# Reworked first-attention value product and output evacuation, with a new software-pipeline order and new weight-load slots

A Trainium2 kernel in raw Bass, reviewed for correctness before it was run.

## The reference

~~~python
import numpy as np
import jax
import jax.numpy as jnp
def _softmax(x, axis=-1):
    return jax.nn.softmax(x, axis=axis)
def _gelu(x):
    return jax.nn.gelu(x, approximate=True)
def _silu(x):
    return jax.nn.silu(x)
def _sigmoid(x):
    return jax.nn.sigmoid(x)
def _layernorm(x, axis=-1, eps=1e-05):
    m = jnp.mean(x, axis=axis, keepdims=True)
    v = jnp.var(x, axis=axis, keepdims=True)
    return (x - m) / jnp.sqrt(v + eps)
def _scatter_add(tgt, idx, src, axis=0):
    return tgt.at[idx].add(src)
def _segment_sum(src, seg, n):
    return jax.ops.segment_sum(src, seg, n)
kernel_name = 'mk_adaln_ffn_d1_seqx_r8_82b808'
def setup_inputs(seed: int=0):
    np.random.seed(seed)
    _w = jnp.asarray
    def _rec_inputs():
        import jax
        import jax.numpy as jnp
        _rk = jax.random.key(seed)
        x = -0.0003929 + 0.9999 * jax.random.normal(jax.random.fold_in(_rk, 1), (128, 32, 256), jnp.float32)
        _lenS = 32 - jax.random.randint(jax.random.fold_in(_rk, 7), (128,), 0, max(1, 32 // 4) + 1, jnp.int32)
        _lenS2 = 32 - jax.random.randint(jax.random.fold_in(_rk, 8), (128,), 0, max(1, 32 // 4) + 1, jnp.int32)
        cond_2048 = 0.00782532 + 1.00527 * jax.random.normal(jax.random.fold_in(_rk, 11), (128, 256), jnp.float32)
        return (x, cond_2048)
    x, cond_2048 = _rec_inputs()
    def _L0_cond_setup():
        import jax, jax.numpy as jnp
        import numpy as np
        HEADS = 16
        EPS = 1e-06
        def _rms_norm(x, g):
            xf = x.astype(jnp.float32)
            y = xf * jax.lax.rsqrt(jnp.mean(xf * xf, axis=-1, keepdims=True) + EPS)
            return y.astype(x.dtype) * g
        key = jax.random.key(seed)
        ks = jax.random.split(key, 6)
        b, n, dim, emb_dim = (4, 256, 256, 256)
        d_head = dim // HEADS
        return {'x': jax.random.normal(ks[0], (b, n, dim), jnp.float32), 'emb': jax.random.normal(ks[1], (b, 1, emb_dim), jnp.float32), 'W_emb': jax.random.normal(ks[2], (emb_dim, 2 * dim), jnp.float32) * emb_dim ** (-0.5), 'b_emb': jnp.zeros((2 * dim,), jnp.float32), 'g_norm': jnp.ones((dim,), jnp.float32), 'W_qkv': jax.random.normal(ks[3], (dim, 3 * dim), jnp.float32) * dim ** (-0.5), 'g_q': jnp.ones((d_head,), jnp.float32), 'g_k': jnp.ones((d_head,), jnp.float32), 'W_out': jax.random.normal(ks[4], (dim, dim), jnp.float32) * dim ** (-0.5)}
    _L0_cond_all = _L0_cond_setup()
    _L0_cond_in = {k: v for k, v in _L0_cond_all.items() if k in ('W_emb', 'b_emb', 'g_norm', 'W_qkv', 'g_q', 'g_k', 'W_out')}
    del _L0_cond_all
    def _L0_ffn_setup():
        import jax, jax.numpy as jnp
        import numpy as np
        B_, S, D = (2, 256, 256)
        F_ = 1024
        R = 16
        H = 16
        HD = D // H
        MOD_SCALE = 0.1
        EPS = 1e-06
        def _rmsnorm(x, w):
            v = jnp.mean(x * x, axis=-1, keepdims=True)
            return x * jax.lax.rsqrt(v + EPS) * w
        def _attention(x, Wq, Wk, Wv, Wo):
            b, s, d = x.shape
            q = (x @ Wq.T).reshape(b, s, H, HD)
            k = (x @ Wk.T).reshape(b, s, H, HD)
            v = (x @ Wv.T).reshape(b, s, H, HD)
            scores = jnp.einsum('bqhd,bkhd->bhqk', q, k) / np.sqrt(HD).astype(np.float32)
            causal = jnp.tril(jnp.ones((s, s), bool))
            scores = jnp.where(causal, scores, jnp.finfo(scores.dtype).min)
            probs = jax.nn.softmax(scores, axis=-1)
            out = jnp.einsum('bhqk,bkhd->bqhd', probs, v).reshape(b, s, d)
            return out @ Wo.T
        key = jax.random.key(seed)
        ks = jax.random.split(key, 12)
        sd = 0.02
        return {'hidden_states': jax.random.normal(ks[0], (B_, S, D), jnp.float32), 'ln1_w': jnp.ones((D,), jnp.float32), 'ln2_w': jnp.ones((D,), jnp.float32), 'Wq': jax.random.normal(ks[1], (D, D), jnp.float32) * sd, 'Wk': jax.random.normal(ks[2], (D, D), jnp.float32) * sd, 'Wv': jax.random.normal(ks[3], (D, D), jnp.float32) * sd, 'Wo': jax.random.normal(ks[4], (D, D), jnp.float32) * sd, 'A': jax.random.normal(ks[5], (D, R), jnp.float32) * (0.01 / np.sqrt(D)), 'B': jax.random.normal(ks[6], (R, F_), jnp.float32) * (0.01 / np.sqrt(R)), 'W_in_base': jax.random.normal(ks[7], (F_, D), jnp.float32) * sd, 'W_up_base': jax.random.normal(ks[8], (F_, D), jnp.float32) * sd, 'W_down': jax.random.normal(ks[9], (D, F_), jnp.float32) * sd}
    _L0_ffn_all = _L0_ffn_setup()
    _L0_ffn_in = {k: v for k, v in _L0_ffn_all.items() if k in ('ln1_w', 'ln2_w', 'Wq', 'Wk', 'Wv', 'Wo', 'A', 'B', 'W_in_base', 'W_up_base', 'W_down')}
    del _L0_ffn_all
    return {'x': x, 'cond_2048': cond_2048, 'L0_cond_W_emb': _L0_cond_in['W_emb'], 'L0_cond_b_emb': _L0_cond_in['b_emb'], 'L0_cond_g_norm': _L0_cond_in['g_norm'], 'L0_cond_W_qkv': _L0_cond_in['W_qkv'], 'L0_cond_g_q': _L0_cond_in['g_q'], 'L0_cond_g_k': _L0_cond_in['g_k'], 'L0_cond_W_out': _L0_cond_in['W_out'], 'L0_ffn_ln1_w': _L0_ffn_in['ln1_w'], 'L0_ffn_ln2_w': _L0_ffn_in['ln2_w'], 'L0_ffn_Wq': _L0_ffn_in['Wq'], 'L0_ffn_Wk': _L0_ffn_in['Wk'], 'L0_ffn_Wv': _L0_ffn_in['Wv'], 'L0_ffn_Wo': _L0_ffn_in['Wo'], 'L0_ffn_A': _L0_ffn_in['A'], 'L0_ffn_B': _L0_ffn_in['B'], 'L0_ffn_W_in_base': _L0_ffn_in['W_in_base'], 'L0_ffn_W_up_base': _L0_ffn_in['W_up_base'], 'L0_ffn_W_down': _L0_ffn_in['W_down']}
def reference(x, cond_2048, L0_cond_W_emb, L0_cond_b_emb, L0_cond_g_norm, L0_cond_W_qkv, L0_cond_g_q, L0_cond_g_k, L0_cond_W_out, L0_ffn_ln1_w, L0_ffn_ln2_w, L0_ffn_Wq, L0_ffn_Wk, L0_ffn_Wv, L0_ffn_Wo, L0_ffn_A, L0_ffn_B, L0_ffn_W_in_base, L0_ffn_W_up_base, L0_ffn_W_down):
    import jax
    import jax.numpy as jnp
    def _L0_cond_ref(x, emb, W_emb, b_emb, g_norm, W_qkv, g_q, g_k, W_out):
        import jax, jax.numpy as jnp
        import numpy as np
        HEADS = 16
        EPS = 1e-06
        def _rms_norm(x, g):
            xf = x.astype(jnp.float32)
            y = xf * jax.lax.rsqrt(jnp.mean(xf * xf, axis=-1, keepdims=True) + EPS)
            return y.astype(x.dtype) * g
        b, n, dim = x.shape
        h = HEADS
        d = dim // h
        scale_shift = emb @ W_emb + b_emb
        scale, shift = jnp.split(scale_shift, 2, axis=-1)
        xn = _rms_norm(x, g_norm) * (1.0 + scale) + shift
        qkv = xn @ W_qkv
        qkv = qkv.reshape(b, n, 3, h, d)
        q, k, v = jnp.moveaxis(qkv, 2, 0)
        q = jnp.swapaxes(q, 1, 2)
        k = jnp.swapaxes(k, 1, 2)
        v = jnp.swapaxes(v, 1, 2)
        q = _rms_norm(q, g_q)
        k = _rms_norm(k, g_k)
        logits = jnp.einsum('bhqd,bhkd->bhqk', q, k) * d ** (-0.5)
        attn = jax.nn.softmax(logits, axis=-1)
        o = jnp.einsum('bhqk,bhkd->bhqd', attn, v)
        o = jnp.swapaxes(o, 1, 2).reshape(b, n, dim)
        return o + o @ W_out
    def _L0_ffn_ref(hidden_states, ln1_w, ln2_w, Wq, Wk, Wv, Wo, A, B, W_in_base, W_up_base, W_down):
        import jax, jax.numpy as jnp
        import numpy as np
        B_, S, D = (2, 256, 256)
        F_ = 1024
        R = 16
        H = 16
        HD = D // H
        MOD_SCALE = 0.1
        EPS = 1e-06
        def _rmsnorm(x, w):
            v = jnp.mean(x * x, axis=-1, keepdims=True)
            return x * jax.lax.rsqrt(v + EPS) * w
        def _attention(x, Wq, Wk, Wv, Wo):
            b, s, d = x.shape
            q = (x @ Wq.T).reshape(b, s, H, HD)
            k = (x @ Wk.T).reshape(b, s, H, HD)
            v = (x @ Wv.T).reshape(b, s, H, HD)
            scores = jnp.einsum('bqhd,bkhd->bhqk', q, k) / np.sqrt(HD).astype(np.float32)
            causal = jnp.tril(jnp.ones((s, s), bool))
            scores = jnp.where(causal, scores, jnp.finfo(scores.dtype).min)
            probs = jax.nn.softmax(scores, axis=-1)
            out = jnp.einsum('bhqk,bkhd->bqhd', probs, v).reshape(b, s, d)
            return out @ Wo.T
        residual = hidden_states
        x = _rmsnorm(hidden_states, ln1_w)
        attn = _attention(x, Wq, Wk, Wv, Wo)
        mod = MOD_SCALE * jnp.tanh(attn @ A)
        h = _rmsnorm(residual, ln2_w)
        gate_pre = h @ W_in_base.T + mod * (h @ A) @ B
        gate = jax.nn.silu(gate_pre)
        up = h @ W_up_base.T
        mlp_out = gate * up @ W_down.T
        return residual + mlp_out
    x = x + _L0_ffn_ref(_L0_cond_ref(x, cond_2048[:, None, :], L0_cond_W_emb, L0_cond_b_emb, L0_cond_g_norm, L0_cond_W_qkv, L0_cond_g_q, L0_cond_g_k, L0_cond_W_out), L0_ffn_ln1_w, L0_ffn_ln2_w, L0_ffn_Wq, L0_ffn_Wk, L0_ffn_Wv, L0_ffn_Wo, L0_ffn_A, L0_ffn_B, L0_ffn_W_in_base, L0_ffn_W_up_base, L0_ffn_W_down)
    return x
_drawn_inputs = setup_inputs
def setup_inputs(seed=0):
    import zlib
    import numpy as np
    out = dict(_drawn_inputs(seed))
    spreads = {'L0_cond_b_emb': (0.0, 0.1),
     'L0_cond_g_norm': (1.0, 0.2),
     'L0_cond_g_q': (1.0, 0.2),
     'L0_cond_g_k': (1.0, 0.2),
     'L0_ffn_ln1_w': (1.0, 0.6),
     'L0_ffn_ln2_w': (1.0, 0.6)}
    factors = {'L0_ffn_Wq': 64.0,
     'L0_ffn_Wk': 64.0,
     'L0_ffn_Wv': 64.0,
     'L0_ffn_Wo': 64.0,
     'L0_ffn_A': 64.0,
     'L0_ffn_B': 64.0,
     'L0_ffn_W_in_base': 2.77,
     'L0_ffn_W_up_base': 2.704,
     'L0_ffn_W_down': 2.74}
    for name, (base, spread) in spreads.items():
        noise = np.random.default_rng([zlib.crc32(name.encode()), seed]).standard_normal(out[name].shape)
        drawn = base * np.exp(spread * noise) if base else spread * noise
        out[name] = jnp.asarray(drawn.astype(out[name].dtype))
    for name, factor in factors.items():
        out[name] = (out[name] * factor).astype(out[name].dtype)
    return out
~~~

## The kernel before

This version passed the check below.

Parts that the change does not touch are left out, as marked.

~~~python
from contextlib import ExitStack
import numpy as np
import concourse.bass as bass
from concourse import mybir
ALU = mybir.AluOpType
ACT = mybir.ActivationFunctionType
F32 = mybir.dt.float32
F32R = mybir.dt.float32r
BF16 = mybir.dt.bfloat16
I32 = mybir.dt.int32
AX_X = mybir.AxisListType.X
P = 128
B, S, D = 128, 32, 256
H, HD = 16, 16
FF, R = 1024, 16
KT = D // P
TB = 2
BLOCK = TB * P
NB = B * S // BLOCK
SEQS = BLOCK // S
FC = FF // P
PAIRS = FC // 2
EPS = 1e-6
RSQRT_GUESS = float(0x5F3759DF)
NEWTON_STEPS = 3
ORDER = [
    ("x_load", 2), ("b_pv0", -1), ("b_v_out1", -1), ("a_shift0", 0), ("b_exp1", -1), ("f_up3", -2),
    ("f_tanh3", -2), ("b_rowsum1", -1), ("a_exp0", 0), ("f_hi2", -2), ("b_pv1", -1), ("b_weigh1", -1),
    ("a_rowsum0", 0), ("a_v", 0), ("f_lo1", -2), ("b_flip1", -1), ("x_norm1", 1), ("f_half3", -2), ("b_pv2", -1),
    ("a_v_out", 0), ("a_weigh0", 0), ("f_down1", -2), ("a_shift1", 0), ("f_lo2", -2), ("f_mul3", -2),
    ("b_pv3", -1), ("a_exp1", 0), ("f_hi3", -2), ("f_down2", -2), ("a_flip0", 0), ("f_lo3", -2), ("m_tanh", -1),
    ("a_rowsum1", 0), ("x_square", 2), ("m_mul", -1), ("a_pv0", 0), ("a_weigh1", 0), ("x_turn", 1), ("m_turn", -1),
    ("a_flip1", 0), ("a_pv1", 0), ("m_out", -1), ("f_gate0", -1), ("a_pv2", 0), ("f_tanh0", -1), ("f_up0", -1),
    ("f_half0", -1), ("x_scale", 1), ("f_mul0", -1), ("a_pv3", 0), ("x_shift", 1), ("f_gate1", -1), ("o_hi", 0),
    ("o_lo", 0), ("x_hi", 1), ("f_tanh1", -1), ("r_mm", 0), ("x_lo", 1), ("f_hi0", -1), ("f_half1", -1),
    ("a_qk1", 1), ("r_square", 0), ("f_down3", -2), ("r_rms", 0), ("a_square1", 1), ("a_qk0", 1), ("f_out", -2),
    ("r_norm1", 0), ("f_up1", -1), ("r_norm0", 0), ("f_store", -2), ("r_load", 0), ("a_sum1", 1), ("a_square0", 1),
    ("a_sum0", 1), ("r_turn", 0), ("f_mul1", -1), ("f_gate2", -1), ("r_hi", 0), ("r_lo", 0), ("r_add", 0),
    ("b_k", 0), ("f_tanh2", -1), ("a_rms", 1), ("a_copy1", 1), ("b_q", 0), ("b_k_out0", 0), ("b_k_out1", 0),
    ("f_up2", -1), ("b_q_out", 0), ("f_half2", -1), ("a_scale1", 1), ("a_copy0", 1), ("f_hi1", -1),
    ("b_scores0", 0), ("a_scale0", 1), ("x_norm0", 2), ("a_turn1", 1), ("f_lo0", -1), ("a_turn0", 1), ("b_v0", 0),
    ("a_k_out0", 1), ("b_scores1", 0), ("b_v_out0", 0), ("f_gate3", -1), ("a_k_out1", 1), ("b_shift0", 0),
    ("a_q_out", 1), ("f_mul2", -1), ("b_exp0", 0), ("a_scores0", 1), ("f_down0", -1), ("b_rowsum0", 0),
    ("b_shift1", 0), ("b_weigh0", 0), ("a_scores1", 1), ("b_v1", 0), ("b_flip0", 0),
]
FIRST = -max(s for _, s in ORDER)
LAST = NB - 1 - min(s for _, s in ORDER)
LOOP_FROM = 2 * ((3 - min(s for _, s in ORDER)) // 2)
LOOP_TO = LOOP_FROM + 2 * ((NB + FIRST - LOOP_FROM) // 2)
SHIFT = dict(ORDER)
X_BANK_READER = {"x_turn": "x_scale", "a_v": "a_v_out", "r_turn": "r_lo", "b_v0": "b_v_out0", "b_v1": "b_v_out1"}
X_BANK_ORDER = [name for name, _ in ORDER if name in X_BANK_READER]
PIECES = [("qkv0", 768), ("qkv1", 768), ("w_out", 512), ("q2", 512), ("k2", 512), ("a2", 32),
          ("in0", 1024), ("in1", 1024), ("up0", 1024), ("up1", 1024), ("down0", 1024), ("down1", 1024),
          ("b", 1024)]
WEIGHTS_AT = [
    (-1, "r_rms", 2), (-1, "r_hi", 3), (-1, "b_k_out1", 4), (-1, "b_v0", 5), (-1, "b_v0", "v2"),
    (-1, "b_shift1", 6), (0, "a_rowsum0", 7), (0, "f_lo3", 8), (0, "a_pv2", 9), (0, "f_tanh1", 10),
    (0, "f_out", 11), (0, "r_add", 12),
]
def bass_adaln_attention_ffn(nc, x, condT, w_emb, b_emb, g_norm, w_qkv, gq, gk, w_out, ln1, ln2,
                             wqT, wkT, wv, wo, a_w, b_w, w_inT, w_upT, w_downT,
                             ident_d, heads_d, causal_d, out):
    xv = x.rearrange("(n t p) d -> n p t d", t=TB, p=P)
    outv = out.rearrange("(n t p) d -> n p t d", t=TB, p=P)
    with ExitStack() as ctx:
        def sb(name, shape, dt=F32):
            return ctx.enter_context(nc.sbuf_tensor(name, shape, dt))
        def sem(name):
            return ctx.enter_context(nc.semaphore(name))
# ... lines 71 to 96 left out
        outb = [sb(f"outb{q}", [P, TB, D]) for q in range(2)]
        tok = sb("tok", [P, TB, D])
        tok2 = sb("tok2", [P, TB, D])
        junk = sb("junk", [P, 2, TB, D])
        xm = sb("xm", [P, KT, BLOCK])
        ah, al = sb("ah", [P, KT, BLOCK], F32R), sb("al", [P, KT, BLOCK], F32R)
        oh, ol = sb("oh", [P, KT, BLOCK], F32R), sb("ol", [P, KT, BLOCK], F32R)
        uh = [sb(f"uh{q}", [P, KT, BLOCK], F32R) for q in range(2)]
        ul = [sb(f"ul{q}", [P, KT, BLOCK], F32R) for q in range(2)]
        sq = sb("sq", [P, TB, 2 * D])
        qk = sb("qk", [P, TB, 2 * D])
        vpad = sb("vpad", [P, TB, H, 2 * HD])
        vs2 = sb("vs2", [P, TB, D + R])
        q1T, q2T = sb("q1T", [P, TB, KT, P]), sb("q2T", [P, KT, TB, P])
        k1p, k2p = sb("k1p", [P, TB, KT, 4, 2, S]), sb("k2p", [P, KT, TB, 4, 2, S])
        za, zb = sb("za", [P, TB, H, S]), sb("zb", [P, TB, H, S])
        pTa, pTb = sb("pTa", [P, TB, H, S]), sb("pTb", [P, TB, H, S])
        mxa, mxb = sb("mxa", [P, TB, H]), sb("mxb", [P, TB, H])
        rsa, rsb = sb("rsa", [P, TB, H]), sb("rsb", [P, TB, H])
        ria, rib = sb("ria", [P, TB, H]), sb("rib", [P, TB, H])
        ss, rx = sb("ss", [P, 66]), sb("rx", [P, 66])
# ... lines 118 to 127 left out
        Ab = ctx.enter_context(nc.psum_tensor("a_banks", [P, 2, 512], F32))
        Bb = ctx.enter_context(nc.psum_tensor("b_banks", [P, 2, 512], F32))
        Xb = ctx.enter_context(nc.psum_tensor("x_bank", [P, 512], F32))
        Gb = ctx.enter_context(nc.psum_tensor("gate_bank", [P, 512], F32))
        Ub = ctx.enter_context(nc.psum_tensor("up_bank", [P, 512], F32))
        Db = ctx.enter_context(nc.psum_tensor("down_bank", [P, 512], F32))
# ... lines 134 to 141 left out
        summed = {x: [sem(f"{x}_summed{t}") for t in range(TB)] for x in "ab"}
        rms_steps, r_rms_steps, first_rms_steps = sem("rms_steps"), sem("r_rms_steps"), sem("first_rms_steps")
        first_rms = sem("first_rms")
        m_steps = sem("m_steps")
        emb_loaded, v2_loaded = sem("emb_loaded"), sem("v2_loaded")
        piece_loaded = [sem(f"piece_loaded{i}") for i in range(2)]
        piece_split, piece_hi = sem("piece_split"), sem("piece_hi")
        emb_mm, m_mm, v2_mm = sem("emb_mm"), sem("m_mm"), sem("v2_mm")
        prep, mblk_done, v2_split = sem("prep"), sem("mblk_done"), sem("v2_split")
        pads_zeroed, v_zeroed, adaln_done = sem("pads_zeroed"), sem("v_zeroed"), sem("adaln_done")
        def wait(eng, s, n, per=1, k=None):
            count = (n if per == 1 else n * per) + (per if k is None else k)
            if not isinstance(count, int) or count > 0:
                eng.wait_ge(s, count)
        def wait_dma(eng, s, n, odd):
            if isinstance(n, int):
                if n >= 0:
                    eng.wait_ge(s, 16 * (n // 2 + 1))
            else:
                eng.wait_ge(s, 8 * n + (8 if odd else 16))
        def wait_x_bank(pe, name, n):
            p = n - SHIFT[name]
# ... lines 164 to 171 left out
        def period(do, p, odd, weights=None):
            for name, shift in ORDER:
# ... lines 174 to 178 left out
                if not isinstance(n, int) or 0 <= n < NB:
                    do(name, n, (odd + shift) % 2)
        def run(eng, do, weights=None, looped=True):
            for p in range(FIRST, LOOP_FROM):
                period(do, p, p % 2, weights)
# ... lines 184 to 221 left out
        def by_tile(bank):
            return bank[:, :].rearrange("p (t d) -> p t d", t=TB)
        def by_seq(ap):
            return ap.rearrange("p k (b s) -> p k b s", s=S)
        def scores_of(banks, t):
            strips = banks[:, :, :].rearrange("p i (j x) -> p (i j) x", j=2)
            return strips[:, :, t * P:(t + 1) * P].rearrange("p r (c s) -> p r c s", s=S)
        def by_strip(z):
            return z.rearrange("p (r c) s -> p r c s", r=4)
        def outputs_of(banks):
            strips = banks[:, :, :].rearrange("p i (j x) -> p (i j) x", j=2)
            return strips[:, :, 0:P].rearrange("p b (c s) -> p c b s", s=S)
        def by_token(o):
            return o[:, :, :].rearrange("p k (t b s) -> p (k t) b s", t=TB, s=S)
        block = ctx.enter_context(nc.Block())
        @block.sync
        def _(sp):
            def load_piece(n):
                if n >= 2:
                    sp.wait_ge(piece_split, n - 1)
                name = piece_names[n]
# ... lines 243 to 258 left out
                else:
                    w = {"w_out": w_out, "q2": wqT, "k2": wkT, "a2": a_w}[name]
                    src = w.rearrange("(k p) n -> p k n", p=P)
                    dst = dst.rearrange("p (k n) -> p k n", k=KT)
                sp.dma_start(dst, src).then_inc(to, 16)
            def do(name, n, odd):
                if name == "x_load":
                    wait(sp, done["x_norm0"], n - 2)
                    wait(sp, done["x_norm1"], n - 2)
                    sp.dma_start(xa[odd][:, :, :], xv[bass.ds(n, 1)].rearrange("n p t d -> p (n t) d")).then_inc(
                        x_loaded[odd], 16)
                elif name == "r_load":
                    wait(sp, f_out, n - 2)
                    sp.dma_start(xres[odd][:, :, :], xv[bass.ds(n, 1)].rearrange("n p t d -> p (n t) d")).then_inc(
                        xres_loaded[odd], 16)
                elif name == "f_store":
                    wait(sp, f_out, n)
                    sp.dma_start(outv[bass.ds(n, 1)].rearrange("n p t d -> p (n t) d"), outb[odd][:, :, :]).then_inc(
                        out_stored[odd], 16)
            def weights(n):
# ... lines 279 to 303 left out
        def _(pe):
            def token_major(dst, stat, w, c0, c1, t):
                for k in range(KT):
                    for j, (a, b) in enumerate(((0, 0), (0, 1), (1, 0))):
                        mm = pe.matmul(dst, stat[a][:, k, t * P:(t + 1) * P], w[b][:, k, c0:c1],
                                       start=(k == 0 and j == 0), stop=(k == KT - 1 and j == 2))
                return mm
            def feature_major(dst, w, c0, mov, first=True, last=True):
                for k in range(KT):
                    for j, (a, b) in enumerate(((0, 0), (0, 1), (1, 0))):
# ... lines 314 to 316 left out
                return mm
            def scores(banks, strips, stat, mov, start):
                for t in range(TB):
                    for m in range(KT):
# ... lines 321 to 328 left out
            def do(name, n, odd):
                if name == "x_turn":
                    wait(pe, done["x_norm0"], n)
                    wait(pe, done["x_norm1"], n)
                    wait_x_bank(pe, name, n)
                    if isinstance(n, int) and n == 0:
                        pe.wait_ge(emb_loaded, 16 * 10)
                    for t in range(TB):
                        for k in range(KT):
                            mm = pe.transpose(Xb[:, k * BLOCK + t * P:k * BLOCK + (t + 1) * P],
                                              tok[:, t, k * P:(k + 1) * P], ident[:, :])
                    mm.then_inc(done[name], 1)
                elif name in ("a_qk0", "a_qk1"):
                    t = int(name[-1])
                    wait(pe, done["x_lo"], n)
                    wait(pe, done["o_hi"], n - 1)
                    wait(pe, done["o_lo"], n - 1)
                    if isinstance(n, int) and n == 0:
                        pe.wait_ge(piece_split, 2)
                    token_major(Ab[:, t, :], (ah, al), wqkv, 0, 512, t).then_inc(done[name], 1)
                elif name == "a_v":
                    wait(pe, done["x_lo"], n)
                    wait_x_bank(pe, name, n)
                    if isinstance(n, int) and n == 0:
                        pe.wait_ge(piece_split, 2)
                    for t in range(TB):
# ... lines 355 to 362 left out
                elif name in ("a_scores0", "a_scores1"):
                    i = int(name[-1])
                    if i == 0:
                        wait(pe, done["a_q_out"], n)
                        wait(pe, done["a_k_out0"], n)
                        wait(pe, done["a_k_out1"], n)
                    else:
                        wait(pe, done["a_scores0"], n)
                    scores(Ab, (i, i + 2), lambda t, m: q1T[:, t, m, :],
                           lambda t, m: k1p[:, t, m].rearrange("p b h s -> p (b h s)"), True).then_inc(done[name], 1)
                elif name[:4] == "a_pv":
                    t, i = divmod(int(name[-1]), 2)
                    wait(pe, done[f"a_flip{t}"], n)
                    if t + i == 0:
                        wait(pe, done["a_shift1"], n)
                        wait(pe, done["a_v_out"], n)
                    else:
                        wait(pe, done[f"a_pv{2 * t + i - 1}"], n)
                    for m in range(KT):
                        for h in range(2):
                            for r in range(4):
                                for b in (i, i + 2):
                                    rows = slice(32 * b, 32 * b + 32)
                                    c = (b % 2) * 256 + (2 * m + t) * 32
                                    mm = pe.matmul(Ab[32 * r:32 * r + 32, b // 2, c:c + 32], vpad[rows, t, 8 * m + 2 * r + h, :],
                                                   pTa[rows, t, 4 * r + 2 * m + h, :], start=(m + h == 0), stop=(h == 1),
                                                   skip_group_check=True)
                    mm.then_inc(done[name], 1)
                elif name == "r_mm":
                    wait(pe, done["o_lo"], n)
                    wait(pe, done["m_tanh"], n - 1)
                    if isinstance(n, int) and n == 0:
                        pe.wait_ge(piece_split, 3)
                    for t in range(TB):
                        mm = token_major(Bb[:, 0, t * D:(t + 1) * D], (oh, ol), wres, 0, D, t)
                    mm.then_inc(done[name], 1)
                elif name == "r_turn":
                    wait(pe, done["r_norm0"], n)
                    wait(pe, done["r_norm1"], n)
                    wait_x_bank(pe, name, n)
                    for t in range(TB):
# ... lines 404 to 407 left out
                elif name in ("b_q", "b_k"):
                    i = int(name == "b_k")
                    wait(pe, done["r_lo"], n)
                    if i == 0:
                        wait(pe, done["r_add"], n)
                    else:
                        wait(pe, done["m_out"], n - 1)
                    if isinstance(n, int) and n == 0:
                        pe.wait_ge(piece_split, 4 + i)
# ... lines 417 to 419 left out
                elif name in ("b_v0", "b_v1"):
                    t = int(name[-1])
                    wait(pe, done["r_lo"], n)
                    wait_x_bank(pe, name, n)
                    if isinstance(n, int) and n == 0:
                        pe.wait_ge(piece_split, 6)
                        pe.wait_ge(v2_split, 2)
                    token_major(Xb[:, 0:D + R], (uh[odd], ul[odd]), wqkv2, 2 * D, 3 * D + R, t).then_inc(done[name], 1)
                elif name in ("b_scores0", "b_scores1"):
                    i = int(name[-1])
                    if i == 0:
                        wait(pe, done["b_q_out"], n)
                        wait(pe, done["b_k_out0"], n)
                        wait(pe, done["b_k_out1"], n)
                        if isinstance(n, int) and n == 0:
                            pe.wait_ge(prep, 3)
# ... lines 436 to 527 left out
        def _(act):
            def do(name, n, odd):
                if name == "x_square":
                    wait_dma(act, x_loaded[odd], n, odd)
                    wait(act, done["a_rms"], n - 2)
                    if isinstance(n, int) and n == 1:
                        act.wait_ge(first_rms, 1)
# ... lines 535 to 538 left out
                elif name in ("x_norm0", "x_norm1"):
                    t = int(name[-1])
                    if isinstance(n, int) and n == 0:
                        act.wait_ge(first_rms, 1)
                    wait(act, done["a_rms"], n - 1)
                    wait(act, done["x_turn"], n - 1)
                    act.activation(tok[:, t, :], xa[odd][:, t, :], ACT.Copy, scale=rx[:, 64 + t:65 + t]).then_inc(done[name], 1)
                elif name == "x_hi":
                    wait(act, done["x_shift"], n)
                    for last_use in ("a_qk0", "a_qk1", "a_v"):
                        wait(act, done[last_use], n - 1)
                    act.activation(ah[:, :, :], xm[:, :, :], ACT.Copy).then_inc(done[name], 1)
                elif name in ("a_square0", "a_square1"):
                    t = int(name[-1])
                    wait(act, done[f"a_qk{t}"], n)
                    wait(act, done[f"a_sum{t}"], n - 1)
                    act.activation(sq[:, t, :], Ab[:, t, :], ACT.Square, scale=0.25).then_inc(done[name], 1)
                elif name in ("a_copy0", "a_copy1"):
                    t = int(name[-1])
                    wait(act, done[f"a_qk{t}"], n)
                    wait(act, done[f"a_turn{t}"], n - 1)
                    act.activation(qk[:, t, :], Ab[:, t, :], ACT.Copy).then_inc(done[name], 1)
                elif name == "a_v_out":
                    wait(act, done["a_v"], n)
                    wait(act, done["a_pv3"], n - 1)
                    if isinstance(n, int) and n == 0:
                        act.wait_ge(v_zeroed, 1)
                    whole = vpad[:, :, :, :].rearrange("p t h d -> p (t h d)")
                    dst = bass.AP(whole.tensor, whole.offset, [whole.ap[0], [64, TB * H // 2], [32 + HD, 2], [1, HD]])
                    act.activation(dst, Xb[:, :].rearrange("p (a h d) -> p a h d", h=2, d=HD), ACT.Copy).then_inc(done[name], 1)
                elif name == "a_q_out":
                    wait(act, done["a_turn0"], n)
                    wait(act, done["a_turn1"], n)
                    wait(act, done["a_scores1"], n - 1)
                    if isinstance(n, int) and n == 0:
                        act.wait_ge(prep, 4)
                    act.activation(q1T[:, :, :, :].rearrange("p t m n -> p t (m n)"), Ab[:, :, 0:256], ACT.Copy,
                                   scale=gcol[:, 2:3]).then_inc(done[name], 1)
                elif name in ("a_k_out0", "a_k_out1"):
                    h = int(name[-1])
                    wait(act, done["a_turn0"], n)
                    wait(act, done["a_turn1"], n)
                    wait(act, done["a_scores1"], n - 1)
                    act.activation(k1p[:, :, :, :, h, :].rearrange("p t m b s -> p t (m b) s"),
                                   Ab[:, :, 256:512].rearrange("p t (c s) -> p t c s", s=S), ACT.Copy,
                                   scale=kmask[:, h:h + 1]).then_inc(done[name], 1)
                elif name in ("a_exp0", "a_exp1"):
                    t = int(name[-1])
                    wait(act, done[f"a_shift{t}"], n)
                    act.activation(za[:, t], za[:, t], ACT.Exp).then_inc(done[name], 1)
                elif name == "o_hi":
                    wait(act, done["a_pv3"], n)
                    wait(act, done["r_mm"], n - 1)
                    act.activation(by_token(oh), outputs_of(Ab), ACT.Copy).then_inc(done[name], 1)
                elif name == "r_square":
                    wait(act, done["r_mm"], n)
                    wait(act, done["r_rms"], n - 1)
                    for t in range(TB):
                        ins = act.activation(junk[:, 1, t, :], Bb[:, 0, t * D:(t + 1) * D], ACT.Square, scale=1.0 / 16,
                                             accum_out=ssr[:, t:t + 1])
                    ins.then_inc(done[name], 1)
                elif name in ("r_norm0", "r_norm1"):
                    t = int(name[-1])
                    wait(act, done["r_rms"], n)
                    wait(act, done["r_turn"], n - 1)
                    act.activation(tok2[:, t, :], Bb[:, 0, t * D:(t + 1) * D], ACT.Copy,
                                   scale=rr[:, t:t + 1]).then_inc(done[name], 1)
                elif name == "r_hi":
                    wait(act, done["r_turn"], n)
                    wait(act, f_gate, n - 2, PAIRS)
                    wait(act, f_up, n - 2, PAIRS)
                    act.activation(uh[odd][:, :, :], by_k(Xb), ACT.Copy).then_inc(done[name], 1)
                elif name == "b_q_out":
                    wait(act, done["b_q"], n)
                    wait(act, done["b_scores1"], n - 1)
                    act.activation(q2T[:, :, :, :].rearrange("p m t n -> p (m t n)"), Bb[:, 0, :], ACT.Copy).then_inc(
                        done[name], 1)
                elif name in ("b_k_out0", "b_k_out1"):
                    h = int(name[-1])
                    wait(act, done["b_k"], n)
                    wait(act, done["b_scores1"], n - 1)
                    act.activation(k2p[:, :, :, :, h, :].rearrange("p m t b s -> p (m t b) s"),
                                   Bb[:, 1, :].rearrange("p (c s) -> p c s", s=S), ACT.Copy,
                                   scale=kmask[:, h:h + 1]).then_inc(done[name], 1)
                elif name in ("b_v_out0", "b_v_out1"):
                    t = int(name[-1])
                    wait(act, done[f"b_v{t}"], n)
                    wait(act, done[f"b_pv{2 * t + 1}"], n - 1)
                    wait(act, done["m_mul"], n - 1)
                    act.activation(vs2[:, t, :], Xb[:, 0:D + R], ACT.Copy).then_inc(done[name], 1)
                elif name in ("b_exp0", "b_exp1"):
                    t = int(name[-1])
                    wait(act, done[f"b_shift{t}"], n)
                    act.activation(zb[:, t], zb[:, t], ACT.Exp).then_inc(done[name], 1)
                elif name == "m_tanh":
                    wait(act, done["b_pv1"], n)
                    wait(act, done["b_pv3"], n)
                    wait(act, done["m_mul"], n - 1)
                    act.activation(th16[:, :, :], Bb[:, 0, 0:TB * R].rearrange("p (t r) -> p t r", r=R), ACT.Tanh).then_inc(
                        done[name], 1)
# ... lines 639 to 675 left out
        def _(dve):
            def rsqrt(dst, src, work, steps, n, before_last, signal):
                a, y, u = work
                count = {"k": 0}
# ... lines 680 to 692 left out
                before_last()
                dve.scalar_tensor_tensor(out=dst, in0=u, scalar=1.5, in1=y, op0=ALU.add, op1=ALU.mult).then_inc(signal, 1)
            def softmax(name, n, x, banks, z, pT, mx, rs, ri):
                t = int(name[-1])
# ... lines 697 to 703 left out
                    dve.tensor_tensor(by_strip(z[:, t]), sc, m4.unsqueeze(3).to_broadcast([P, 4, 4, S]),
                                      ALU.subtract).then_inc(done[name], 1)
                elif name[2:-1] == "rowsum":
                    wait(dve, done[f"{x}_exp{t}"], n)
                    dve.tensor_reduce(rs[:, t, :], z[:, t], AX_X, ALU.add).then_inc(summed[x][t], 1)
                    wait(dve, summed[x][t], n)
                    dve.reciprocal(ri[:, t, :], rs[:, t, :]).then_inc(done[name], 1)
                else:
                    wait(dve, done[f"{x}_weigh{t}"], n)
                    wait(dve, done[f"{x}_pv{2 * t + 1}"], n - 1)
                    dve.transpose(pT[:, t].rearrange("p h s -> p (h s)"),
                                  z[:, t].rearrange("p h s -> p (h s)")).then_inc(done[name], 1)
            def do(name, n, odd):
                if name == "x_scale":
                    wait(dve, done["x_turn"], n)
                    wait(dve, done["x_hi"], n - 1)
                    wait(dve, done["x_lo"], n - 1)
                    sc = scaleT[:, :, bass.ds(n * SEQS, SEQS)]
                    dve.tensor_tensor(by_seq(xm[:, :, :]), by_seq(by_k(Xb)),
                                      sc.unsqueeze(3).to_broadcast([P, KT, SEQS, S]), ALU.mult).then_inc(done[name], 1)
                elif name == "a_rms":
                    wait(dve, done["a_sum1"], n)
                    wait(dve, done["a_sum0"], n)
                    if not isinstance(n, int) or n + 1 < NB:
                        wait(dve, done["x_square"], n + 1)
                    def free():
                        wait(dve, done["a_scale0"], n - 1)
                        wait(dve, done["a_scale1"], n - 1)
                        wait(dve, done["x_norm0"], n)
                        wait(dve, done["x_norm1"], n)
                    rsqrt(rx[:, :], ss[:, :], (nw_a[:, :], nw_y[:, :], nw_t[:, :]), rms_steps, n, free, done[name])
                elif name in ("a_sum0", "a_sum1"):
                    t = int(name[-1])
                    wait(dve, done[f"a_square{t}"], n)
                    wait(dve, done["a_rms"], n - 1)
                    dve.tensor_reduce(ss[:, 32 * t:32 * t + 32], sq[:, t, :].rearrange("p (h d) -> p h d", d=HD), AX_X,
                                      ALU.add).then_inc(done[name], 1)
                elif name[:2] == "a_" and name[2:-1] in ("shift", "rowsum", "flip"):
                    softmax(name, n, "a", Ab, za, pTa, mxa, rsa, ria)
                elif name[:2] == "b_" and name[2:-1] in ("shift", "rowsum", "flip"):
                    softmax(name, n, "b", Bb, zb, pTb, mxb, rsb, rib)
                elif name == "o_lo":
                    wait(dve, done["o_hi"], n)
                    dve.tensor_tensor(by_token(ol), outputs_of(Ab), by_token(oh).bitcast(F32),
                                      ALU.subtract).then_inc(done[name], 1)
                elif name == "r_add":
                    wait(dve, done["r_norm0"], n)
                    wait(dve, done["r_norm1"], n)
                    wait_dma(dve, xres_loaded[odd], n, odd)
                    dve.tensor_tensor(xres[odd][:, :, :], by_tile(Bb[:, 0, :]), xres[odd][:, :, :],
                                      ALU.add).then_inc(done[name], 1)
                elif name == "r_rms":
                    wait(dve, done["r_square"], n)
                    def free():
                        wait(dve, done["r_norm0"], n - 1)
                        wait(dve, done["r_norm1"], n - 1)
                    rsqrt(rr[:, :], ssr[:, :], (nr_a[:, :], nr_y[:, :], nr_t[:, :]), r_rms_steps, n, free, done[name])
                elif name == "r_lo":
                    wait(dve, done["r_hi"], n)
                    dve.tensor_tensor(ul[odd][:, :, :], by_k(Xb), uh[odd][:, :, :].bitcast(F32),
                                      ALU.subtract).then_inc(done[name], 1)
                elif name == "m_mul":
                    wait(dve, done["m_tanh"], n)
                    wait(dve, done["m_turn"], n - 1)
                    dve.scalar_tensor_tensor(out=m16[:, :, :], in0=th16[:, :, :], scalar=0.1,
                                             in1=vs2[:, :, D:D + R], op0=ALU.mult, op1=ALU.mult).then_inc(m_steps, 1)
                    wait(dve, m_steps, n, 2, 1)
                    dve.tensor_copy(mt[:, :, 0:R].bitcast(F32R), m16[:, :, :])
# ... lines 772 to 775 left out
                elif name[:6] == "f_half":
# ... lines 777 to 779 left out
                    dve.scalar_tensor_tensor(out=whole, in0=whole, scalar=1.0, in1=Gb[:, :], op0=ALU.add,
                                             op1=ALU.mult).then_inc(f_half, 1)
                elif name[:5] == "f_mul":
                    c = int(name[5])
# ... lines 784 to 786 left out
                    dve.tensor_tensor(gu[:, c % 2].rearrange("p c n -> p (c n)"),
                                      th[:, :, :].rearrange("p c n -> p (c n)"), Ub[:, :], ALU.mult).then_inc(f_mul, 1)
                elif name == "f_out":
                    wait(dve, f_down, n, PAIRS)
# ... lines 791 to 843 left out
            for k in range(KT):
                dve.tensor_scalar(scaleT[:, k, :], Db[:, k * B:(k + 1) * B], small[:, 4 + k:5 + k],
                                  small[:, 6 + k:7 + k], ALU.add, ALU.mult)
                ins = dve.tensor_scalar(shiftT[:, k, :], Db[:, (2 + k) * B:(3 + k) * B], small[:, 2 + k:3 + k],
                                        None, ALU.add)
            ins.then_inc(adaln_done, 1)
            dve.wait_ge(adaln_done, 1)
            weights(0)
            weights(1)
# ... lines 853 to 861 left out
        def _(pool):
            def do(name, n, odd):
                if name == "x_shift":
                    wait(pool, done["x_scale"], n)
                    sh = shiftT[:, :, bass.ds(n * SEQS, SEQS)]
                    xmv = by_seq(xm[:, :, :])
                    pool.tensor_tensor(xmv, xmv, sh.unsqueeze(3).to_broadcast([P, KT, SEQS, S]), ALU.add).then_inc(
                        done[name], 1)
                elif name == "x_lo":
                    wait(pool, done["x_hi"], n)
                    pool.tensor_tensor(al[:, :, :], xm[:, :, :], ah[:, :, :].bitcast(F32), ALU.subtract).then_inc(done[name], 1)
                elif name in ("a_scale0", "a_scale1"):
                    t = int(name[-1])
                    wait(pool, done[f"a_copy{t}"], n)
                    wait(pool, done["a_rms"], n)
                    heads_of = qk[:, t, :].rearrange("p (h d) -> p h d", d=HD)
                    pool.tensor_tensor(heads_of, heads_of,
                                       rx[:, 32 * t:32 * t + 32].unsqueeze(2).to_broadcast([P, 2 * H, HD]),
                                       ALU.mult).then_inc(done[name], 1)
                elif name in ("a_weigh0", "a_weigh1", "b_weigh0", "b_weigh1"):
                    t = int(name[-1])
                    z, ri = (za, ria) if name[0] == "a" else (zb, rib)
                    wait(pool, done[f"{name[0]}_rowsum{t}"], n)
                    pool.tensor_tensor(z[:, t], z[:, t], ri[:, t, :].unsqueeze(2).to_broadcast([P, H, S]),
                                       ALU.mult).then_inc(done[name], 1)
                elif name[:4] == "f_lo":
                    c = int(name[4])
                    wait(pool, f_hi, n, PAIRS, c + 1)
                    pool.tensor_tensor(gl[:, c % 2], gu[:, c % 2], gh[:, c % 2].bitcast(F32), ALU.subtract).then_inc(f_lo, 1)
            pool.memset(vpad[:, :, :, :], 0.0).then_inc(v_zeroed, 1)
            run(pool, do)
def kernel(**inputs):
    import concourse.bacc as _bacc
    from concourse.bass_utils import run_bass_kernel_spmd as _run
    i = {k: np.asarray(v) for k, v in inputs.items()}
    q = np.arange(P) % S
    heads = (np.arange(P)[:, None] // HD == np.arange(8)[None, :]).astype(np.float32)
    causal = np.where(np.arange(S)[None, :] <= q[:, None], 0.0, -3.0e38).astype(np.float32)
    arrays = {
# ... lines 901 to 906 left out
        "gq": np.tile(i["L0_cond_g_q"], (P, H)),
        "gk": np.tile(i["L0_cond_g_k"], (P, H)),
# ... lines 909 to 926 left out
    for name, a in arrays.items():
        a = np.ascontiguousarray(a)
        sent[f"in_{name}"] = a
        args.append(nc.dram_tensor(f"in_{name}", a.shape, mybir.dt.from_np(a.dtype), kind="ExternalInput").ap())
    args.append(nc.dram_tensor("out_0", (B * S, D), F32, kind="ExternalOutput").ap())
# ... lines 932 to 935 left out
~~~

## The change

The first attention's probability-times-value product no longer uses a zero-padded value tile with accumulating matmul pairs. One matmul now handles two heads at once with a 64-column moving operand, and a masked copy plus a masked multiply-add pick the block-diagonal halves into a new SBUF tile `o1`. This halves the PV matmul count, cuts four PV steps to two, and frees the attention banks earlier. `ORDER` and `WEIGHTS_AT` are rescheduled around the shorter chain.

~~~diff
--- before.py
+++ after.py
@@ -23,26 +23,26 @@
 EPS = 1e-6
 RSQRT_GUESS = float(0x5F3759DF)
 NEWTON_STEPS = 3
 ORDER = [
-    ("x_load", 2), ("b_pv0", -1), ("b_v_out1", -1), ("a_shift0", 0), ("b_exp1", -1), ("f_up3", -2),
-    ("f_tanh3", -2), ("b_rowsum1", -1), ("a_exp0", 0), ("f_hi2", -2), ("b_pv1", -1), ("b_weigh1", -1),
-    ("a_rowsum0", 0), ("a_v", 0), ("f_lo1", -2), ("b_flip1", -1), ("x_norm1", 1), ("f_half3", -2), ("b_pv2", -1),
-    ("a_v_out", 0), ("a_weigh0", 0), ("f_down1", -2), ("a_shift1", 0), ("f_lo2", -2), ("f_mul3", -2),
-    ("b_pv3", -1), ("a_exp1", 0), ("f_hi3", -2), ("f_down2", -2), ("a_flip0", 0), ("f_lo3", -2), ("m_tanh", -1),
-    ("a_rowsum1", 0), ("x_square", 2), ("m_mul", -1), ("a_pv0", 0), ("a_weigh1", 0), ("x_turn", 1), ("m_turn", -1),
-    ("a_flip1", 0), ("a_pv1", 0), ("m_out", -1), ("f_gate0", -1), ("a_pv2", 0), ("f_tanh0", -1), ("f_up0", -1),
-    ("f_half0", -1), ("x_scale", 1), ("f_mul0", -1), ("a_pv3", 0), ("x_shift", 1), ("f_gate1", -1), ("o_hi", 0),
-    ("o_lo", 0), ("x_hi", 1), ("f_tanh1", -1), ("r_mm", 0), ("x_lo", 1), ("f_hi0", -1), ("f_half1", -1),
-    ("a_qk1", 1), ("r_square", 0), ("f_down3", -2), ("r_rms", 0), ("a_square1", 1), ("a_qk0", 1), ("f_out", -2),
-    ("r_norm1", 0), ("f_up1", -1), ("r_norm0", 0), ("f_store", -2), ("r_load", 0), ("a_sum1", 1), ("a_square0", 1),
-    ("a_sum0", 1), ("r_turn", 0), ("f_mul1", -1), ("f_gate2", -1), ("r_hi", 0), ("r_lo", 0), ("r_add", 0),
-    ("b_k", 0), ("f_tanh2", -1), ("a_rms", 1), ("a_copy1", 1), ("b_q", 0), ("b_k_out0", 0), ("b_k_out1", 0),
-    ("f_up2", -1), ("b_q_out", 0), ("f_half2", -1), ("a_scale1", 1), ("a_copy0", 1), ("f_hi1", -1),
-    ("b_scores0", 0), ("a_scale0", 1), ("x_norm0", 2), ("a_turn1", 1), ("f_lo0", -1), ("a_turn0", 1), ("b_v0", 0),
-    ("a_k_out0", 1), ("b_scores1", 0), ("b_v_out0", 0), ("f_gate3", -1), ("a_k_out1", 1), ("b_shift0", 0),
-    ("a_q_out", 1), ("f_mul2", -1), ("b_exp0", 0), ("a_scores0", 1), ("f_down0", -1), ("b_rowsum0", 0),
-    ("b_shift1", 0), ("b_weigh0", 0), ("a_scores1", 1), ("b_v1", 0), ("b_flip0", 0),
+    ("x_load", 2), ("b_weigh1", -1), ("b_v1", -1), ("a_shift0", 0), ("b_pv0", -1), ("b_v_out1", -1),
+    ("x_norm1", 1), ("a_v", 0), ("b_flip1", -1), ("a_exp1", 0), ("a_exp0", 0), ("f_half3", -2), ("b_pv1", -1),
+    ("a_v_out", 0), ("f_mul3", -2), ("x_norm0", 1), ("a_rowsum1", 0), ("f_down2", -2), ("a_rowsum0", 0),
+    ("a_weigh1", 0), ("b_pv2", -1), ("a_weigh0", 0), ("a_flip1", 0), ("x_turn", 1), ("x_scale", 1), ("b_pv3", -1),
+    ("x_shift", 1), ("a_flip0", 0), ("f_up0", -1), ("m_tanh", -1), ("x_square", 2), ("f_hi3", -2), ("m_mul", -1),
+    ("a_pv0", 0), ("x_hi", 1), ("m_turn", -1), ("a_pv1", 0), ("x_lo", 1), ("m_out", -1), ("f_gate0", -1),
+    ("o_odd", 0), ("f_lo3", -2), ("o_even", 0), ("o_hi", 0), ("f_down3", -2), ("o_lo", 0), ("f_tanh0", -1),
+    ("f_half0", -1), ("r_mm", 0), ("f_mul0", -1), ("f_out", -2), ("f_gate1", -1), ("r_square", 0), ("r_load", 0),
+    ("f_store", -2), ("r_rms", 0), ("a_qk1", 1), ("f_tanh1", -1), ("a_copy1", 1), ("f_up1", -1), ("f_half1", -1),
+    ("r_norm0", 0), ("a_qk0", 1), ("r_norm1", 0), ("a_square1", 1), ("f_mul1", -1), ("a_sum1", 1), ("r_turn", 0),
+    ("r_add", 0), ("f_gate2", -1), ("r_hi", 0), ("a_square0", 1), ("r_lo", 0), ("a_sum0", 1), ("b_k", 0),
+    ("f_hi0", -1), ("a_copy0", 1), ("a_rms", 1), ("f_lo0", -1), ("f_tanh2", -1), ("b_q", 0), ("b_k_out0", 0),
+    ("b_k_out1", 0), ("f_up2", -1), ("b_q_out", 0), ("a_scale0", 1), ("f_half2", -1), ("b_scores0", 0),
+    ("a_scale1", 1), ("f_mul2", -1), ("a_turn0", 1), ("a_turn1", 1), ("a_q_out", 1), ("f_down0", -1),
+    ("f_hi1", -1), ("b_scores1", 0), ("a_k_out0", 1), ("f_lo1", -1), ("a_k_out1", 1), ("b_v0", 0), ("b_shift0", 0),
+    ("a_scores0", 1), ("f_hi2", -1), ("b_shift1", 0), ("b_exp0", 0), ("f_gate3", -1), ("b_v_out0", 0),
+    ("b_rowsum0", 0), ("b_exp1", 0), ("f_up3", -1), ("f_tanh3", -1), ("b_rowsum1", 0), ("b_weigh0", 0),
+    ("a_scores1", 1), ("b_flip0", 0), ("f_lo2", -1), ("a_shift1", 1), ("f_down1", -1),
 ]
 FIRST = -max(s for _, s in ORDER)
 LAST = NB - 1 - min(s for _, s in ORDER)
 LOOP_FROM = 2 * ((3 - min(s for _, s in ORDER)) // 2)
@@ -53,11 +53,11 @@
 PIECES = [("qkv0", 768), ("qkv1", 768), ("w_out", 512), ("q2", 512), ("k2", 512), ("a2", 32),
           ("in0", 1024), ("in1", 1024), ("up0", 1024), ("up1", 1024), ("down0", 1024), ("down1", 1024),
           ("b", 1024)]
 WEIGHTS_AT = [
-    (-1, "r_rms", 2), (-1, "r_hi", 3), (-1, "b_k_out1", 4), (-1, "b_v0", 5), (-1, "b_v0", "v2"),
-    (-1, "b_shift1", 6), (0, "a_rowsum0", 7), (0, "f_lo3", 8), (0, "a_pv2", 9), (0, "f_tanh1", 10),
-    (0, "f_out", 11), (0, "r_add", 12),
+    (-1, "a_copy1", 2), (-1, "a_sum0", 3), (-1, "a_scale0", 4), (-1, "f_hi1", 5), (-1, "f_hi1", "v2"),
+    (-1, "f_up3", 6), (0, "x_norm1", 7), (0, "x_turn", 8), (0, "f_gate0", 9), (0, "f_out", 10),
+    (0, "a_square1", 11), (0, "f_lo0", 12),
 ]
 def bass_adaln_attention_ffn(nc, x, condT, w_emb, b_emb, g_norm, w_qkv, gq, gk, w_out, ln1, ln2,
                              wqT, wkT, wv, wo, a_w, b_w, w_inT, w_upT, w_downT,
                              ident_d, heads_d, causal_d, out):
@@ -102,11 +102,12 @@
         ah, al = sb("ah", [P, KT, BLOCK], F32R), sb("al", [P, KT, BLOCK], F32R)
         oh, ol = sb("oh", [P, KT, BLOCK], F32R), sb("ol", [P, KT, BLOCK], F32R)
         uh = [sb(f"uh{q}", [P, KT, BLOCK], F32R) for q in range(2)]
         ul = [sb(f"ul{q}", [P, KT, BLOCK], F32R) for q in range(2)]
+        o1 = sb("o1", [P, 4 * KT * TB, S])
         sq = sb("sq", [P, TB, 2 * D])
         qk = sb("qk", [P, TB, 2 * D])
-        vpad = sb("vpad", [P, TB, H, 2 * HD])
+        vs1 = sb("vs1", [P, TB, D])
         vs2 = sb("vs2", [P, TB, D + R])
         q1T, q2T = sb("q1T", [P, TB, KT, P]), sb("q2T", [P, KT, TB, P])
         k1p, k2p = sb("k1p", [P, TB, KT, 4, 2, S]), sb("k2p", [P, KT, TB, 4, 2, S])
         za, zb = sb("za", [P, TB, H, S]), sb("zb", [P, TB, H, S])
@@ -147,9 +148,9 @@
         piece_loaded = [sem(f"piece_loaded{i}") for i in range(2)]
         piece_split, piece_hi = sem("piece_split"), sem("piece_hi")
         emb_mm, m_mm, v2_mm = sem("emb_mm"), sem("m_mm"), sem("v2_mm")
         prep, mblk_done, v2_split = sem("prep"), sem("mblk_done"), sem("v2_split")
-        pads_zeroed, v_zeroed, adaln_done = sem("pads_zeroed"), sem("v_zeroed"), sem("adaln_done")
+        pads_zeroed, adaln_done = sem("pads_zeroed"), sem("adaln_done")
         def wait(eng, s, n, per=1, k=None):
             count = (n if per == 1 else n * per) + (per if k is None else k)
             if not isinstance(count, int) or count > 0:
                 eng.wait_ge(s, count)
@@ -227,11 +228,12 @@
             strips = banks[:, :, :].rearrange("p i (j x) -> p (i j) x", j=2)
             return strips[:, :, t * P:(t + 1) * P].rearrange("p r (c s) -> p r c s", s=S)
         def by_strip(z):
             return z.rearrange("p (r c) s -> p r c s", r=4)
-        def outputs_of(banks):
-            strips = banks[:, :, :].rearrange("p i (j x) -> p (i j) x", j=2)
-            return strips[:, :, 0:P].rearrange("p b (c s) -> p c b s", s=S)
+        def outputs_of(banks, h):
+            return banks[:, :, :].rearrange("p i (c h s) -> p (i c) h s", h=2, s=S)[:, :, h, :]
+        def by_seq_first(o):
+            return o[:, :, :].rearrange("p (b c) s -> p c b s", b=4)
         def by_token(o):
             return o[:, :, :].rearrange("p k (t b s) -> p (k t) b s", t=TB, s=S)
         block = ctx.enter_context(nc.Block())
         @block.sync
@@ -340,10 +342,10 @@
                     mm.then_inc(done[name], 1)
                 elif name in ("a_qk0", "a_qk1"):
                     t = int(name[-1])
                     wait(pe, done["x_lo"], n)
-                    wait(pe, done["o_hi"], n - 1)
-                    wait(pe, done["o_lo"], n - 1)
+                    wait(pe, done["o_odd"], n - 1)
+                    wait(pe, done["o_even"], n - 1)
                     if isinstance(n, int) and n == 0:
                         pe.wait_ge(piece_split, 2)
                     token_major(Ab[:, t, :], (ah, al), wqkv, 0, 512, t).then_inc(done[name], 1)
                 elif name == "a_v":
@@ -369,25 +371,26 @@
                     else:
                         wait(pe, done["a_scores0"], n)
                     scores(Ab, (i, i + 2), lambda t, m: q1T[:, t, m, :],
                            lambda t, m: k1p[:, t, m].rearrange("p b h s -> p (b h s)"), True).then_inc(done[name], 1)
-                elif name[:4] == "a_pv":
-                    t, i = divmod(int(name[-1]), 2)
-                    wait(pe, done[f"a_flip{t}"], n)
-                    if t + i == 0:
-                        wait(pe, done["a_shift1"], n)
+                elif name in ("a_pv0", "a_pv1"):
+                    i = int(name[-1])
+                    if i == 0:
+                        wait(pe, done["a_flip0"], n)
+                        wait(pe, done["a_flip1"], n)
                         wait(pe, done["a_v_out"], n)
                     else:
-                        wait(pe, done[f"a_pv{2 * t + i - 1}"], n)
-                    for m in range(KT):
-                        for h in range(2):
+                        wait(pe, done["a_pv0"], n)
+                    for t in range(TB):
+                        for m in range(KT):
                             for r in range(4):
                                 for b in (i, i + 2):
                                     rows = slice(32 * b, 32 * b + 32)
-                                    c = (b % 2) * 256 + (2 * m + t) * 32
-                                    mm = pe.matmul(Ab[32 * r:32 * r + 32, b // 2, c:c + 32], vpad[rows, t, 8 * m + 2 * r + h, :],
-                                                   pTa[rows, t, 4 * r + 2 * m + h, :], start=(m + h == 0), stop=(h == 1),
-                                                   skip_group_check=True)
+                                    c = (b % 2) * 256 + (2 * m + t) * 64
+                                    hd = (8 * m + 2 * r) * HD
+                                    mm = pe.matmul(Ab[32 * r:32 * r + 32, b // 2, c:c + 64], vs1[rows, t, hd:hd + 32],
+                                                   pTa[rows, t, 4 * r + 2 * m:4 * r + 2 * m + 2, :].rearrange("p h s -> p (h s)"),
+                                                   start=True, stop=True, skip_group_check=True)
                     mm.then_inc(done[name], 1)
                 elif name == "r_mm":
                     wait(pe, done["o_lo"], n)
                     wait(pe, done["m_tanh"], n - 1)
@@ -559,14 +562,10 @@
                     wait(act, done[f"a_turn{t}"], n - 1)
                     act.activation(qk[:, t, :], Ab[:, t, :], ACT.Copy).then_inc(done[name], 1)
                 elif name == "a_v_out":
                     wait(act, done["a_v"], n)
-                    wait(act, done["a_pv3"], n - 1)
-                    if isinstance(n, int) and n == 0:
-                        act.wait_ge(v_zeroed, 1)
-                    whole = vpad[:, :, :, :].rearrange("p t h d -> p (t h d)")
-                    dst = bass.AP(whole.tensor, whole.offset, [whole.ap[0], [64, TB * H // 2], [32 + HD, 2], [1, HD]])
-                    act.activation(dst, Xb[:, :].rearrange("p (a h d) -> p a h d", h=2, d=HD), ACT.Copy).then_inc(done[name], 1)
+                    wait(act, done["a_pv1"], n - 1)
+                    act.activation(vs1[:, :, :].rearrange("p t d -> p (t d)"), Xb[:, :], ACT.Copy).then_inc(done[name], 1)
                 elif name == "a_q_out":
                     wait(act, done["a_turn0"], n)
                     wait(act, done["a_turn1"], n)
                     wait(act, done["a_scores1"], n - 1)
@@ -585,12 +584,16 @@
                 elif name in ("a_exp0", "a_exp1"):
                     t = int(name[-1])
                     wait(act, done[f"a_shift{t}"], n)
                     act.activation(za[:, t], za[:, t], ACT.Exp).then_inc(done[name], 1)
+                elif name == "o_odd":
+                    wait(act, done["a_pv1"], n)
+                    wait(act, done["o_lo"], n - 1)
+                    act.activation(o1[:, :, :], outputs_of(Ab, 1), ACT.Copy, scale=kmask[:, 1:2]).then_inc(done[name], 1)
                 elif name == "o_hi":
-                    wait(act, done["a_pv3"], n)
+                    wait(act, done["o_even"], n)
                     wait(act, done["r_mm"], n - 1)
-                    act.activation(by_token(oh), outputs_of(Ab), ACT.Copy).then_inc(done[name], 1)
+                    act.activation(by_token(oh), by_seq_first(o1), ACT.Copy).then_inc(done[name], 1)
                 elif name == "r_square":
                     wait(act, done["r_mm"], n)
                     wait(act, done["r_rms"], n - 1)
                     for t in range(TB):
@@ -709,9 +712,9 @@
                     wait(dve, summed[x][t], n)
                     dve.reciprocal(ri[:, t, :], rs[:, t, :]).then_inc(done[name], 1)
                 else:
                     wait(dve, done[f"{x}_weigh{t}"], n)
-                    wait(dve, done[f"{x}_pv{2 * t + 1}"], n - 1)
+                    wait(dve, done["a_pv1" if x == "a" else f"b_pv{2 * t + 1}"], n - 1)
                     dve.transpose(pT[:, t].rearrange("p h s -> p (h s)"),
                                   z[:, t].rearrange("p h s -> p (h s)")).then_inc(done[name], 1)
             def do(name, n, odd):
                 if name == "x_scale":
@@ -741,11 +744,15 @@
                 elif name[:2] == "a_" and name[2:-1] in ("shift", "rowsum", "flip"):
                     softmax(name, n, "a", Ab, za, pTa, mxa, rsa, ria)
                 elif name[:2] == "b_" and name[2:-1] in ("shift", "rowsum", "flip"):
                     softmax(name, n, "b", Bb, zb, pTb, mxb, rsb, rib)
+                elif name == "o_even":
+                    wait(dve, done["o_odd"], n)
+                    dve.scalar_tensor_tensor(out=o1[:, :, :], in0=outputs_of(Ab, 0), scalar=kmask[:, 0:1], in1=o1[:, :, :],
+                                             op0=ALU.mult, op1=ALU.add).then_inc(done[name], 1)
                 elif name == "o_lo":
                     wait(dve, done["o_hi"], n)
-                    dve.tensor_tensor(by_token(ol), outputs_of(Ab), by_token(oh).bitcast(F32),
+                    dve.tensor_tensor(by_token(ol), by_seq_first(o1), by_token(oh).bitcast(F32),
                                       ALU.subtract).then_inc(done[name], 1)
                 elif name == "r_add":
                     wait(dve, done["r_norm0"], n)
                     wait(dve, done["r_norm1"], n)
@@ -887,9 +894,8 @@
                 elif name[:4] == "f_lo":
                     c = int(name[4])
                     wait(pool, f_hi, n, PAIRS, c + 1)
                     pool.tensor_tensor(gl[:, c % 2], gu[:, c % 2], gh[:, c % 2].bitcast(F32), ALU.subtract).then_inc(f_lo, 1)
-            pool.memset(vpad[:, :, :, :], 0.0).then_inc(v_zeroed, 1)
             run(pool, do)
 def kernel(**inputs):
     import concourse.bacc as _bacc
     from concourse.bass_utils import run_bass_kernel_spmd as _run
~~~

## The check

The check is the build for the chip, then a run in the instruction-level simulator with its race detector on. The run must end, and the outputs must be finite and agree with the reference within bounds. The ways it can end:

A. it passes
B. a data race: two accesses to the same memory (SBUF, PSUM or DRAM) that nothing orders, a PSUM bank conflict among them
C. a semaphore race: a wait that different increments can meet, or an increment or clear that is not ordered with a wait and can change what the wait sees
D. deadlock or hang: instructions wait on each other for ever, whether the build finds the cycle, the simulator stops, or the run times out
E. NaN or inf turns up in an output or on the way
F. wrong values: finite, but they differ from the reference by more than the check allows
G. a read of memory that was never written or still holds another tile's data, or an access out of bounds
H. the build refuses the kernel: no space, an operand or instruction that the hardware rules do not allow, or a check of the builder such as low-precision accumulation
I. the chip stops the program with an error

## The review, before the run

**PV layout.** The output is `Ab[32r.., b//2, c:c+64]` with `c = (b % 2) * 256 + (2 * m + t) * 64`. The largest start is 256+192=448, so all 512 columns of each bank are covered exactly once.
- The stationary `vs1[rows, t, hd:hd+32]` places heads 8m+2r and 8m+2r+1 on 32 output rows. The moving slice `4r+2m : 4r+2m+2` carries the same two heads.
- `outputs_of` merges `(i c)` to index 4b+2m+t, with stride 64 and 8·64=512, so the merge is legal.
- `by_seq_first` splits that index into b and c=2m+t. `by_token` has c=2k+t, so the shapes agree at [P,4,4,32].
- The unwanted cross-head halves are finite and are multiplied by zero.

**PSUM.** Every PV matmul is `start=True, stop=True`, so nothing accumulates. Under the Trainium skill's PSUM page, `first_mm` clears bits and not data, so earlier columns survive. Row tiles 0 and 2 go to separate banks. Row tiles 1 and 3 reuse those banks only after `wait(pe, done["a_pv0"], n)`.

**Ab.** `a_pv0` waits for both flips, which follow weigh, rowsum, exp and shift of both tiles, so the scores have been read. `o_even` waits for `o_odd`, so ACT and DVE never read the banks together. `a_qk*` waits for both of them at n-1; they are now the only readers of the outputs.

**o1.** ACT writes it after `o_lo` n-1. DVE updates it after `o_odd`, ACT reads it after `o_even`, and DVE reads it after `o_hi`. This is closed.

**vs1 and pTa.** `a_v_out` and `a_flip*` wait for `a_pv1` n-1, which covers both PV steps. The removed memset and `v_zeroed` have no visible user left. SBUF is unchanged: 4096 bytes of `vpad` against 2048+2048.

**Order and deadlock.** Every visible wait targets something earlier in the new linear order.
- `x_norm0` and `x_norm1` at shift 1 read `rx` from `a_rms` of the previous period. `a_rms` n still follows both norms of n.
- `a_shift1` (+1) follows `a_scores1`, and `a_exp1` consumes it next period.
- `b_exp1` and `b_rowsum1` (0) precede `b_weigh1` (-1).
- `b_v1` (-1) follows `b_v_out0`.
- The X-bank cycle is unchanged as a cycle: b_v1, a_v, x_turn, r_turn, b_v0.

**FFN counters.** Each counter still counts pairs 0,1,2,3 per block: gate, up and tanh entirely at -1; half, mul, hi and lo with pair 3 at -2; down with pairs 2 and 3 at -2. Buffer reuse fits. `f_mul1` follows `f_lo3` of the previous block, `f_hi2` follows `f_down0`, `f_hi3` follows `f_down1`, and `f_down0` follows `f_out`. `r_hi` needs all gates and ups of n-2, which end one period earlier. `b_v1` of n-2 precedes those gates on PE, so `uh` and `ul` are safe.

**Loop bounds.** The shift range is still -2..2. The loop covers p=4..13, so n+2 reaches 15 at most.

**Weights.** The events keep their sequence and all fall at p≤0. `r_mm`, `b_k`, `b_q` and `b_v0` of block 0 run at p=0, after their pieces. FFN block 0 starts at p=1.

**DMA.** `r_load` comes after `f_out` of p-2 and before `r_add`. Each parity has its own semaphore.

**Least trust.** Three points rest on code not shown.
- `kmask` must be a pure 0/1 mask. If it also carried the 0.25 attention scale, `o1` would be a quarter of its value. The name and the 0/1 `heads` input argue against that.
- `f_up0` now precedes `f_gate0`, so the weight wait of `f_gate0` cannot serve it at n=0; its own would. The repeated `piece_split` waits in `a_qk`/`a_v` and `b_v0`/`b_v1` suggest that style.
- `a_shift1` now precedes `a_shift0`, so the max step needs a semaphore per tile, or a shared count in the new order. `summed[x][t]` is kept per tile in that way.

Chances: A 0.82, B 0.05, C 0.01, D 0.04, E 0.01, F 0.04, G 0.01, H 0.02, I 0.00.

Forecast: A

## The result

The version passed the check. It also gave the right result on a Trainium2 chip.

## Why

The pass, with the race detector on, and the right result on the chip settle the outcome. The shown code explains it as follows. No run with a part left out is shown, so every "would break" below is reasoning and not run.

**Overwriting the scores.** `a_pv0` and `a_pv1` write all 512 columns of both `Ab` banks, where the scores of both tiles lay. The old explicit wait on `a_shift1` is gone. It is replaced by `wait(pe, done["a_flip0"], n)` and `wait(pe, done["a_flip1"], n)`. Each flip waits for weigh, weigh for rowsum, rowsum for exp, and exp for shift, so both shifts have read their scores. With the `a_flip0` wait alone, the reads of tile 1's scores would be ordered through engine order, such as `a_exp1`, with its wait on `a_shift1`, standing before `a_exp0` on ScalarE; the `a_flip1` wait states that order directly and covers tile 1 of `pTa`.

**Matmuls that share a bank.** Strips b=0 and b=1 both write bank 0, and b=2 and b=3 both write bank 1, on the same quadrants from different row tiles. One step issues only `for b in (i, i + 2)`, which are different banks. `wait(pe, done["a_pv0"], n)` separates the two steps. Each matmul owns its 64 columns and has `start=True, stop=True`. By the Trainium skill's page "PSUM — Partial Sum Buffer", a start clears status bits over the bank and written quadrants but leaves the data, so columns written earlier stay valid. A second accumulating matmul per output, with another start in the same bank and quadrant in between, would have lost partial sums.

**Block-diagonal selection.** Each matmul yields 32 output rows (two heads) by two head columns of 32 queries, so half of it is cross-head and unwanted. `o_odd` writes `outputs_of(Ab, 1)` times `kmask[:, 1:2]`. `o_even` adds `outputs_of(Ab, 0)` times `kmask[:, 0:1]`. With a 0/1 mask each row takes its own head, and the other term is finite times zero. A mask that also carried a scale would have scaled the result.

**Index order.** The write column is `(b % 2) * 256 + (2 * m + t) * 64` in bank `b // 2`, so the block index is 4b+2m+t. `by_seq_first` splits it as (b, c) with c=2m+t, and `by_token` builds c=2k+t. Writing 2t+m instead would have given finite but wrong values.

**Evacuation.** `o_even` waits for `done["o_odd"]`. That keeps ACT and DVE off the same bank together and orders the update of `o1`. `o_hi` waits for `o_even`, `o_lo` for `o_hi`, and the next `o_odd` for `o_lo` of n-1. The next `a_qk0` and `a_qk1` wait for `o_odd` and `o_even` of n-1, the only remaining readers of those outputs. In this order TensorE has also passed `r_mm` of n-1, which waits for `o_lo` and so for `o_even`; the explicit wait on `o_even` keeps DVE's read safe without leaning on that position.

**Reused inputs.** `a_v_out` waits for `a_pv1` of n-1 before it writes `vs1`, and the a-side flips wait for it before they write `pTa`. Since `a_pv1` follows `a_pv0`, one wait covers both steps.

**New order.** In period p a name with shift s handles block p+s. `a_shift1` at +1 follows `a_scores1` at +1, and `a_exp1` at 0 uses it one period later. `b_v1` at -1 reads `uh` and `ul` of block p-1 while `r_hi` writes block p, the other parity. The X-bank turns keep the same cycle: a_v, x_turn, r_turn, b_v0, b_v1. In the feed-forward part `f_lo3` precedes `f_mul1` of the next block, `f_down0` precedes `f_hi2`, and `f_out` precedes the next `f_down0`.

The evidence does not settle how the left-out lines do their part: the max step in the shifts, the waits of the gate and up matmuls, and the construction of `kmask`. The pass shows only that together they suffice.

## On a chip

The check's race detector looks for PSUM bank conflicts, but a simulator pass is not an observation of whether tiled matmuls and engines that run together on real PSUM collide in a bank and quadrant; the Trainium skill's page "PSUM — Partial Sum Buffer" says hardware does not arbitrate such accesses and that wrong data can result. Here the version also gave the right result on a Trainium2 chip, though the number of runs is not shown.

## The review in hindsight

The forecast was right. The deciding step was following the removed `a_shift1` wait through the new waits on both flips, back to the reads of the scores: "`a_pv0` waits for both flips, which follow weigh, rowsum, exp and shift of both tiles, so the scores have been read." The index check from the write column through `outputs_of`, `by_seq_first` and `by_token` closed the other main risk, a finite wrong layout.

The three doubts it kept, the content of `kmask`, the first weight wait of `f_up0` and the per-tile order in the max step, all concern lines that are left out, and it said so.

One sentence is broader than its support: "Every visible wait targets something earlier in the new linear order." The review prints only some of the pairs. For the others, such as `x_hi` on `a_v` of n-1 or `r_mm` on `m_tanh` of n-1, the reader has to convert shifts to periods. Both hold: in period p, `a_v` of block p comes before `x_hi` of block p+1, and `m_tanh` of block p-1 comes before `r_mm` of block p.

## What to carry to other kernels

When a change drops an explicit wait or merges steps, follow the remaining waits back to the last reader of the old data and forward to the next writer. When several matmuls share a PSUM bank and quadrant, check that none accumulates across another's start and that different row tiles of one tiling mode are kept apart. When a software pipeline is reordered, turn every shift into a block number per period and check each producer, consumer and buffer reuse in that order.
